# A change to a kernel

A Trainium2 kernel in raw Bass. Each change is traced through the code before it is run; then its result is given, and at the end why.

## The inputs

The reference program's inputs, by name, type and shape:

~~~text
x: float32 [2, 1024, 2048]
ctx_4096: float32 [2, 2048, 2048]
L0_xattn_x1_scale: float32 [1]
L0_xattn_x1_zp: float32 [1]
L0_xattn_x2_scale: float32 [1]
L0_xattn_x2_zp: float32 [1]
L0_ffn_weight_q3: int8 [131072, 12]
L0_ffn_weight_norm: float32 [131072, 1]
L0_ffn_bias: float32 [2048]
~~~

## The kernel

This version passes the check below. Parts that the changes do not touch are left out, as marked.

~~~python
import concourse.bass as bass
from concourse import mybir
from contextlib import ExitStack
P = 128
B, M, D = 2, 1024, 2048
N = 512
NC = D // N
T = D // P
RT = M // P
NT = B * RT
I = 4
G = NT // I
H1 = B * NC * RT // I
GROUP = 32
BYTES = D * 3 // 8
BP = BYTES // P
EPS = 1e-5
RSQRT_SEED = float(0x5F3759DF)
ROUND = 12582912.0
NEWTON = 3
XL = 7 + 3 * NEWTON
COPIES = 32
YL = 7 + 3 * NEWTON
UNITS = T // 2
WPREP = 3
DVE_SUMS = WPREP + 1
def build(nc, x, ctx, s1, z1, s2, z2, wq, wn, bias, out):
    fp32, fp16, i32, i16, u8 = (mybir.dt.float32, mybir.dt.float16, mybir.dt.int32,
                                mybir.dt.int16, mybir.dt.uint8)
    ALU = mybir.AluOpType
    ACT = mybir.ActivationFunctionType
    AX = mybir.AxisListType
    x_rows = x.rearrange("b m n -> (b m) n")
    out_rows = out.rearrange("b m n -> (b m) n")
    x1_rows = nc.dram_tensor("x1_scratch", [NT * P, D], fp32, kind="Internal").ap()
    stack = ExitStack()
    with stack:
        def sb(name, shape, dt):
            return stack.enter_context(nc.sbuf_tensor(name, shape, dt))
        def sem(name):
            return stack.enter_context(nc.semaphore(name))
        W = sb("W", [P, NC, 2, T, N], fp16)
        u2 = W[:, 1]
        def u1T_rows(b, r, half):
            rows_ = W[:, NC - 1 - b].rearrange("p a t n -> p (a t n)")
            if half is None:
                return rows_[:, bass.ds(r * D, D)]
            return rows_[:, bass.ds(r * D + half * (D // 2), D // 2)]
# ... lines 49 to 59 left out
        def y_parts(g, i):
            return full_h if isinstance(g, int) and g == 0 and i % 2 == 1 else rows
        resid = sb("resid", [P, I, N], fp32)
        misc = sb("misc", [P, D], fp32)
# ... lines 64 to 96 left out
        acc = [stack.enter_context(nc.psum_tensor(f"acc{i}", [P, N], fp32)) for i in range(I)]
        tpA = stack.enter_context(nc.psum_tensor("tpA", [P, 2 * N], fp16))
        tpB = stack.enter_context(nc.psum_tensor("tpB", [P, 2 * N], fp16))
        tp = [tpA, tpB]
        psC = stack.enter_context(nc.psum_tensor("psC", [P, N], fp32))
        tpW = stack.enter_context(nc.psum_tensor("tpW", [P, 2 * N], fp16))
# ... lines 103 to 122 left out
        ctx_rounded = sem("ctx_rounded")
        u2_ready = sem("u2_ready")
        col_link = sem("col_link")
        colpart_ready = sem("colpart_ready")
# ... lines 127 to 158 left out
        def tiles_before(h, i):
            return I * h + i + 1
        @block.sync
        def _(sp):
            def load_resid(h, i):
                if h < H1:
                    s, j = h // 2, h % 2
                    n, c = RT * (s // NC) + I * j + i, s % NC
                    src = x_rows[n * P:(n + 1) * P, c * N:(c + 1) * N]
                else:
                    g, c = (h - H1) // NC, (h - H1) % NC
                    src = x1_rows[(I * g + i) * P:(I * g + i + 1) * P, c * N:(c + 1) * N]
                if h > 0:
                    sp.wait_ge(stored[i], 16 * h)
                sp.dma_start(resid[:, i], src).then_inc(resid_loaded[i], 16)
            def load_ahead(h, i):
                if i == 0:
                    load_resid(h, 3)
                elif h + 1 < H1 + G * NC:
                    load_resid(h + 1, i - 1)
            def store_x1(h, i):
                s, j = h // 2, h % 2
                n, c = RT * (s // NC) + I * j + i, s % NC
                sp.wait_ge(tile_done, tiles_before(h, i))
                sp.dma_start(x1_rows[n * P:(n + 1) * P, c * N:(c + 1) * N], resid[:, i]).then_inc(stored[i], 16)
            def load_y0(i):
                if i == 0:
                    sp.wait_ge(acc_ready, RT * NC)
                    for n in range(I):
                        sp.wait_ge(stored[n], 16 * RT)
                sp.dma_start(y0_in[:, i], x1_rows[i * P:(i + 1) * P, :]).then_inc(y0_loaded[i], 16)
            def load_x1(g, i):
                y = g * I + i
                if isinstance(g, int) and g == 1 and i < 2:
                    sp.wait_ge(wl_ready, NC * UNITS)
                else:
                    sp.wait_ge(yl_ready, y - 1)
                sp.dma_start(y_in[i % 2], x1_rows[bass.ds(y * P, P), :]).then_inc(x1_loaded[i % 2], 16)
            def load_weights(c):
                if isinstance(c, int) and c == 0:
                    sp.wait_ge(amax_ready, 1)
                else:
                    sp.wait_ge(code_link, 16 * c)
                sp.dma_start(bytes_in, wq_chunks[:, bass.ds(c * NC, NC), :]).then_inc(bytes_loaded, 16)
                sp.dma_start(norms_in[:, :, :], wn_chunks[:, bass.ds(c * NC, NC), :]).then_inc(norms_loaded, 16)
# ... lines 204 to 215 left out
            def next_x(m):
                sp.wait_ge(x_rounded, m - 3)
                sp.dma_start(x_in[:, m % 4], x_rows[m * P:(m + 1) * P, :]).then_inc(x_loaded[m % 4], 16)
# ... lines 219 to 243 left out
            def step2(g, c, last_c, last_g, weights=False):
# ... lines 245 to 247 left out
                for i in range(I):
# ... lines 249 to 257 left out
                    elif last_c:
                        n, cc, j, hh = g * I + (I + i - 1), 0, i - 1, h + 1
                    else:
                        n, cc, j, hh = g * I + (i - 1), c + 1, i - 1, h + 1
                    if not (last_g and last_c and i > 0):
# ... lines 263 to 272 left out
                load_x1(g + 1, 1)
                with sp.Fori(0, NC - 1) as c:
                    step2(g, c, False, False)
                step2(g, NC - 1, True, False)
            with sp.Fori(0, NC - 1) as c:
                step2(G - 1, c, False, True)
            step2(G - 1, NC - 1, True, True)
            for i in range(I):
                sp.wait_ge(stored[i], 16 * (H1 + G * NC))
        @block.gpsimd
        def _(pool):
            pool.memset(ones_h[:, :], 1.0).then_inc(const_set, 1)
            pool.memset(ident_h[:, :], 0.0).then_inc(ident_clear, 1)
            pool.memset(ident_f[:, :], 0.0).then_inc(ident_clear, 1)
            pool.wait_ge(ident_clear, 2)
            for m in (ident_h, ident_f):
                pool.affine_select(out=m[:, :], in_=m[:, :], compare_op=ALU.not_equal, fill=1.0, base=0,
                                   pattern=[[-1, P]], channel_multiplier=1).then_inc(const_set, 1)
            pool.wait_ge(amax_ready, 1)
            pool.partition_all_reduce(gmax, amax, P, bass.bass_isa.ReduceOp.max).then_inc(gmax_ready, 1)
        @block.scalar
        def _(act):
            def load_ctx(v):
                b, c, q = v // 16, v // 4 % NC, v % 4
                load_ctx_at(2 + v % 2, b * D + q * 4 * P, c * N)
            def load_ctx_at(slot, row, col):
                src = ctx_rows[bass.ds(row, 4 * P), bass.ds(col, N)]
                act.dma_start(ctx_in[:, slot].rearrange("p (t n) -> p t n", t=4),
                              src.rearrange("(t p) n -> p t n", p=P)).then_inc(ctx_loaded[slot], 16)
            def load_x(pair, a):
                slot = 2 * (pair % 2) + a
                act.dma_start(x_in[:, slot], x_rows[(pair * 2 + a) * P:(pair * 2 + a + 1) * P, :]).then_inc(x_loaded[slot], 16)
            def round_ctx(vp, a):
                v = vp * 2 + a
                if isinstance(vp, int) and vp < 2:
                    slot = (v + 2) % 4
                    act.wait_ge(ctx_loaded[slot], 16)
                else:
                    slot = 2 + a
                    act.wait_ge(ctx_loaded[slot], vp * 16)
                if not (isinstance(v, int) and v == 0):
                    act.wait_ge(u2_ready, v)
                act.activation(ctx_q, ctx_in[:, slot], ACT.Relu, bias=par[:, 3:4], scale=inv2).then_inc(ctx_rounded, 1)
            def round_x(pair, a, load):
                m, slot = pair * 2 + a, 2 * (pair % 2) + a
                act.wait_ge(x_loaded[slot], 16 * (pair // 2 + 1))
                act.wait_ge(xstat_link, pair * XL + XL)
                if not (isinstance(m, int) and m == 0):
                    act.wait_ge(u1_ready, m)
                act.activation(x_q, x_in[:, slot], ACT.Relu, bias=small[:, 6, a:a + 1],
                               scale=small[:, 5, a:a + 1]).then_inc(x_rounded, 1)
                if load is not None:
                    act.wait_ge(x_rounded, m + 1)
                    load_x(load, a)
            def transposed_x(pair, slot, b):
                m = pair * 2 + slot
                for a in range(2):
                    act.wait_ge(u1T_done, m * 2 + (a + 1))
                    act.activation(u1T_rows(b, m - RT * b, a), tp[a][:, :], ACT.Copy).then_inc(u1T_ready, 1)
            def shift_rows(s):
                act.wait_ge(colsum_done, s + 1)
                act.activation(shift, psC[0:2 * COPIES, :], ACT.Copy, scale=d1c[0:2 * COPIES]).then_inc(shift_high, 1)
            def weights_prep(c):
                act.wait_ge(normsT_done, c + 1)
                act.wait_ge(bytesT_done, c + 1)
                act.wait_ge(wscale_link, 5)
                act.activation(scaled, psC[:, :], ACT.Copy, scale=wscale).then_inc(scaled_ready, 1)
                for w, (bank, half) in enumerate(((tpB, 0), (tpW, 1))):
                    act.activation(words[:, w].bitcast(fp32), bank[:, half * N:(half + 1) * N], ACT.Copy,
                                   scale=65536.0).then_inc(top_ready, 1)
            def weights_high(n, c, t, src):
                act.wait_ge(wf_ready, n + 1)
                act.activation(W[:, c, 0, bass.ds(t, 2), :], src, ACT.Copy).then_inc(wh_ready, 1)
            def y_high(g, i):
                y = g * I + i
                if isinstance(g, int) and g == 0:
                    src = y0_in[:, i]
                    act.wait_ge(y0_loaded[i], 16)
                else:
                    src = y_in[i % 2]
                    act.wait_ge(x1_loaded[i % 2], g * 32 + (16 * (i // 2) - 16))
                if isinstance(g, int) and g == 0:
                    act.wait_ge(ystat_link, YL)
                else:
                    act.wait_ge(ystat_link, y * YL - 2 * YL)
                if not (isinstance(g, int) and g == 0):
                    act.wait_ge(yT_done, y * 4 - 2)
                    act.wait_ge(yl_ready, y)
                elif y >= 2:
                    act.wait_ge(yT_done, y * 4 - 6)
                    act.wait_ge(yl_ready, y - 1)
                else:
                    act.wait_ge(u1T_done, 2 * NT)
                    act.wait_ge(u2_ready, 4 * B * NC)
                act.activation(y_parts(g, i)[:, 0], src, ACT.Identity, bias=small[:, 6, i:i + 1],
                               scale=small[:, 5, i:i + 1]).then_inc(yh_ready, 1)
            def transposed_y(y, i, part):
                for a in range(2):
                    act.wait_ge(yT_done, y * 4 + (2 * part + a + 1))
                    act.activation(yT[:, i, part, a * T // 2:(a + 1) * T // 2, :].rearrange("p t m -> p (t m)"),
                                   tpy[2 * part + a], ACT.Copy).then_inc(yT_ready, 1)
            ctx_rows = ctx.rearrange("b k n -> (b k) n")
            def ctx_unit(v):
                round_ctx(v // 2, v % 2)
                act.wait_ge(ctx_rounded, v + 1)
                load_ctx(v + 2)
            act.wait_ge(par_loaded, 64)
            act.activation(warm, par[:, 0:1], ACT.Relu)
            act.wait_ge(drv_ready, 1)
            round_ctx(0, 0)
            round_x(0, 0, None)
            round_ctx(0, 1)
            round_x(0, 1, None)
            transposed_x(0, 0, 0)
            transposed_x(0, 1, 0)
            round_x(1, 0, None)
            round_ctx(1, 0)
            round_x(1, 1, None)
            round_ctx(1, 1)
            shift_rows(0)
            transposed_x(1, 0, 0)
            transposed_x(1, 1, 0)
            round_x(2, 0, 4)
            round_x(2, 1, 4)
            ctx_unit(4)
            transposed_x(2, 0, 0)
            transposed_x(2, 1, 0)
            ctx_unit(5)
            round_x(3, 0, 5)
            round_x(3, 1, 5)
            transposed_x(3, 0, 0)
            transposed_x(3, 1, 0)
            ctx_unit(6)
            round_x(4, 0, 6)
            ctx_unit(7)
            round_x(4, 1, 6)
            for s in range(1, B * NC - 1):
                shift_rows(s)
                def step(j):
                    h = j + 2 * s
                    def ctx_step(a):
                        round_ctx(h + 2, a)
                        if isinstance(j, int):
                            if h + 3 >= 2 * B * NC:
                                return
                            now = nxt = (h + 3) // 2
                        else:
                            now, nxt = s + 1, s + 2
                        act.wait_ge(ctx_rounded, h * 2 + (a + 5))
                        row = [b * D + q * 4 * P for b, q in ((now // NC, 2 + a), (nxt // NC, a))]
                        col = [n % NC * N for n in (now, nxt)]
                        load_ctx_at(2 + a, j * (row[1] - row[0]) + row[0] if now != nxt else row[(h + 3) % 2 == 0],
                                    j * (col[1] - col[0]) + col[0])
                    ctx_step(0)
                    if s in (1, 2):
                        transposed_x(h + 2, 0, 1)
                        if h < 5:
                            round_x(h + 3, 0, h + 5 if h < 3 else None)
                        transposed_x(h + 2, 1, 1)
                    ctx_step(1)
                    if s in (1, 2) and h < 5:
                        round_x(h + 3, 1, h + 5 if h < 3 else None)
                    if s == 2 and j == 1:
                        weights_prep(0)
                    if s >= WPREP:
                        n = j + 2 * (s - WPREP)
                        weights_high(n, 0, n * 2, wf)
                if s in (1, 2, B * NC - 2):
                    for j in range(2):
                        step(j)
                else:
                    with act.Fori(0, 2) as j:
                        step(j)
            shift_rows(B * NC - 1)
            y_high(0, 0)
            act.wait_ge(shift_ready, B * NC)
            act.wait_ge(ctx_rounded, 4 * B * NC)
            y_high(0, 1)
            for i in range(I):
                transposed_y(i, i, 0)
                if i < I - 2:
                    y_high(0, i + 2)
                transposed_y(i, i, 1)
            def next_group(g):
                y_high(g + 1, 0)
                for i in range(I):
                    act.wait_ge(acc_ready, g * (I * NC) + (I * (H1 + NC - 1) + i + 1))
                    transposed_y(g * I + (I + i), i, 0)
                    if i < I - 1:
                        y_high(g + 1, i + 1)
                    transposed_y(g * I + (I + i), i, 1)
            def chunk_high(c):
                with act.Fori(0, UNITS // 2) as w:
                    for a in range(2):
                        weights_high(w * 2 + (c * UNITS + a), c, w * 4 + 2 * a, wf2[:, a])
            weights_prep(1)
            act.wait_ge(acc_ready, I * H1)
            chunk_high(1)
            with act.Fori(2, NC) as c:
                weights_prep(c)
                chunk_high(c)
            next_group(0)
            with act.Fori(1, G - 1) as g:
                next_group(g)
        @block.vector
        def _(dve):
            TS, TT, STT = nc.vector.tensor_scalar, nc.vector.tensor_tensor, nc.vector.scalar_tensor_tensor
            def rsqrt(cols, signal, base):
                v, y, t = small[:, 0, cols], small[:, 1, cols], small[:, 2, cols]
                TS(y.bitcast(i32), v.bitcast(i32), -0.5, RSQRT_SEED, ALU.mult, ALU.add).then_inc(signal, 1)
                for k in range(NEWTON):
                    dve.wait_ge(signal, base + (3 * k + 1))
                    TT(t, y, y, ALU.mult).then_inc(signal, 1)
                    dve.wait_ge(signal, base + (3 * k + 2))
                    STT(t, t, -0.5, v, ALU.mult, ALU.mult).then_inc(signal, 1)
                    dve.wait_ge(signal, base + (3 * k + 3))
                    STT(y, t, 1.5, y, ALU.add, ALU.mult).then_inc(signal, 1)
                dve.wait_ge(signal, base + (3 * NEWTON + 1))
            def x_partial(pair, a):
                slot = 2 * (pair % 2) + a
                dve.wait_ge(x_loaded[slot], 16 * (pair // 2 + 1))
                for c in range(NC):
                    last = nc.vector.bn_stats(bn_x[:, a, c, :], x_in[:, slot, c * N:(c + 1) * N])
                if a == 1:
                    last.then_inc(xstat_link, 1)
            def x_scale(pair):
                base = pair * XL
                if not (isinstance(pair, int) and pair == 0):
                    dve.wait_ge(x_rounded, pair * 2)
                dve.wait_ge(xstat_link, base + 1)
                nc.vector.memset(small[:, 4, :], EPS)
                for a in range(2):
                    last = nc.vector.bn_aggr(mv_x[:, a, :], bn_x[:, a].rearrange("p c k -> p (c k)"))
                last.then_inc(xstat_link, 1)
                dve.wait_ge(xstat_link, base + 2)
                TT(small[:, 0, 0:2], mv_x[:, :, 1], small[:, 4, 0:2], ALU.add).then_inc(xstat_link, 1)
                dve.wait_ge(xstat_link, base + 3)
                rsqrt(slice(0, 2), xstat_link, base + 3)
                TS(small[:, 5, 0:2], small[:, 1, 0:2], inv1, None, ALU.mult).then_inc(xstat_link, 1)
                dve.wait_ge(xstat_link, base + (5 + 3 * NEWTON))
                TT(small[:, 3, 0:2], mv_x[:, :, 0], small[:, 5, 0:2], ALU.mult).then_inc(xstat_link, 1)
                dve.wait_ge(xstat_link, base + (6 + 3 * NEWTON))
                TS(small[:, 6, 0:2], small[:, 3, 0:2], -1.0, par[:, 1:2], ALU.mult, ALU.add).then_inc(xstat_link, 1)
            def take_x(pair, slot):
                m = pair * 2 + slot
                dve.wait_ge(x_rounded, m + 1)
                if not (isinstance(m, int) and m < 2):
                    dve.wait_ge(u1T_done, m * 2 - 2)
                TS(rows[:, slot], x_q, 255.0, c1, ALU.min, ALU.subtract).then_inc(u1_ready, 1)
            def take_ctx(vp, slot, s, q):
                dve.wait_ge(ctx_rounded, vp * 2 + (slot + 1))
                if s >= 2:
                    dve.wait_ge(acc_ready, RT * (s - 1))
                TS(u2[:, s % 2, bass.ds(q * 4, 4), :], ctx_q.rearrange("p (t n) -> p t n", t=4),
                   255.0, c2, ALU.min, ALU.subtract).then_inc(u2_ready, 1)
            def sum_ctx(s, j):
                n = j + 2 * (s - DVE_SUMS)
                dve.wait_ge(u2_ready, s * 4 + (j * 2 + 2))
                if not (isinstance(n, int) and n == 0):
                    dve.wait_ge(colpart_ready, n)
                TT(coltmp, u2[:, s % 2, bass.ds(j * 8, 4), :], u2[:, s % 2, bass.ds(j * 8 + 4, 4), :],
                   ALU.add).then_inc(col_link, 1)
                dve.wait_ge(col_link, n * 2 + 1)
                TT(coltmp[:, 0:2], coltmp[:, 0:2], coltmp[:, 2:4], ALU.add).then_inc(col_link, 1)
                dve.wait_ge(col_link, n * 2 + 2)
                if s > DVE_SUMS:
                    dve.wait_ge(colsum_done, s)
                TT(colpart[:, j, :], coltmp[:, 0], coltmp[:, 1], ALU.add).then_inc(colpart_ready, 1)
            def shift_low(s):
                low = slice(COPIES, 2 * COPIES)
                dve.wait_ge(shift_high, s + 1)
                STT(shift[low], psC[low, :], d1c[low], shift[low], ALU.mult, ALU.subtract).then_inc(shift_ready, 1)
            def row_sums(b):
                dve.wait_ge(rowsum_done, RT * (b + 1))
                nc.vector.tensor_copy(rowsum[:, RT * b:RT * (b + 1)], sums[:, RT * b:RT * (b + 1)]).then_inc(rowsum_ready, 1)
            def finish_x1(h, i):
                dve.wait_ge(resid_loaded[i], h * 16 + 16)
                dve.wait_ge(acc_ready, h * I + (i + 1))
                STT(resid[:, i], acc[i][:, :], s12, resid[:, i], ALU.mult, ALU.add).then_inc(tile_done, 1)
            def y_partial(src, i, last_one):
                for c in range(NC):
                    last = nc.vector.bn_stats(bn_1[:, i, c, :], src[:, c * N:(c + 1) * N])
                if last_one:
                    last.then_inc(ystat_link, 1)
            def y_scale(tiles, base):
                cols = slice(tiles[0], tiles[-1] + 1)
                dve.wait_ge(ystat_link, base + 1)
                nc.vector.memset(small[:, 4, :], EPS)
                for i in tiles:
                    last = nc.vector.bn_aggr(mv_1[:, i, :], bn_1[:, i].rearrange("p c k -> p (c k)"))
                last.then_inc(ystat_link, 1)
                dve.wait_ge(ystat_link, base + 2)
                TT(small[:, 0, cols], mv_1[:, cols, 1], small[:, 4, cols], ALU.add).then_inc(ystat_link, 1)
                dve.wait_ge(ystat_link, base + 3)
                rsqrt(cols, ystat_link, base + 3)
                TT(small[:, 3, cols], mv_1[:, cols, 0], small[:, 1, cols], ALU.mult).then_inc(ystat_link, 1)
                nc.vector.tensor_copy(small[:, 5, cols], small[:, 1, cols]).then_inc(ystat_link, 1)
                dve.wait_ge(ystat_link, base + (6 + 3 * NEWTON))
                TS(small[:, 6, cols], small[:, 3, cols], -1.0, None, ALU.mult).then_inc(ystat_link, 1)
            def y_stats(g, i):
                dve.wait_ge(x1_loaded[i % 2], g * 32 + (16 * (i // 2) - 16))
                y_partial(y_in[i % 2], i, True)
                y_scale((i,), g * (I * YL) + (i - 3) * YL)
            def take_y(g, i):
                y = g * I + i
                dve.wait_ge(yh_ready, y + 1)
                src = y0_in[:, i] if isinstance(g, int) and g == 0 else y_in[i % 2]
                TS(src, src, small[:, 5, i:i + 1], small[:, 6, i:i + 1], ALU.mult, ALU.add).then_inc(y_ready, 1)
                dve.wait_ge(y_ready, y + 1)
                if not (isinstance(g, int) and g == 0):
                    dve.wait_ge(yT_done, y * 4)
                elif y >= 2:
                    dve.wait_ge(yT_done, y * 4 - 4)
                parts = y_parts(g, i)
                TT(parts[:, 1], src, parts[:, 0], ALU.subtract).then_inc(yl_ready, 1)
            def weights_in(c):
                dve.wait_ge(norms_loaded, c * 16 + 16)
                if not (isinstance(c, int) and c == 0):
                    dve.wait_ge(normsT_done, c)
                nc.vector.tensor_copy(
                    norms_2[:, :, :].rearrange("p o (k two) -> p (o k) two", two=2),
                    norms_in[:, :, :].rearrange("p o k -> p (o k)").unsqueeze(2).to_broadcast(
                        [P, NC * D // GROUP, 2])).then_inc(norms2_ready, 1)
                dve.wait_ge(bytes_loaded, c * 16 + 16)
                if not (isinstance(c, int) and c == 0):
                    dve.wait_ge(wl_ready, c * UNITS)
                nc.vector.tensor_copy(bytes_h, bytes_in).then_inc(bytesh_ready, 1)
            def weights_words(c):
                for w, (mid, low) in enumerate(((tpA[:, N:2 * N], tpA[:, 0:N]), (tpW[:, 0:N], tpB[:, N:2 * N]))):
                    dve.wait_ge(top_ready, c * 2 + 2)
                    wordf = words[:, w].bitcast(fp32)
                    STT(wordf, mid, 256.0, wordf, ALU.mult, ALU.add).then_inc(word_link, 1)
                    dve.wait_ge(word_link, c * 4 + (2 * w + 1))
                    STT(words[:, w], low, 1.0, wordf, ALU.mult, ALU.add).then_inc(word_link, 1)
            def weights_unit(n, c, word):
                dve.wait_ge(word_link, c * 4 + 4)
                if not (isinstance(n, int) and n == 0):
                    dve.wait_ge(wl_ready, n)
                    dve.wait_ge(code_link, n * 2)
                TS(codes[:, 0], words[:, word], 7, None, ALU.bitwise_and)
                TS(codes[:, 1], words[:, word], 3, 7, ALU.logical_shift_right, ALU.bitwise_and).then_inc(code_link, 1)
                dve.wait_ge(code_link, n * 2 + 1)
                TS(words[:, word], words[:, word], 6, None, ALU.logical_shift_right).then_inc(code_link, 1)
                dve.wait_ge(scaled_ready, c + 1)
                STT(wf, codes, -3.5, scaled.unsqueeze(1).to_broadcast([P, 2, N]), ALU.add, ALU.mult).then_inc(wf_ready, 1)
            def weights_low(n, c, t, src):
                dve.wait_ge(wh_ready, n + 1)
                TT(W[:, c, 1, bass.ds(t, 2), :], src, W[:, c, 0, bass.ds(t, 2), :], ALU.subtract).then_inc(wl_ready, 1)
# ... lines 621 to 634 left out
            def link(ins):
                links[0] += 1
                ins.then_inc(drv_link, 1)
                dve.wait_ge(drv_link, links[0])
            dve.wait_ge(par_loaded, 64)
            nc.vector.reciprocal(inv1, par[:, 0:1])
            nc.vector.reciprocal(inv2, par[:, 2:3])
            link(TT(s12, par[:, 0:1], par[:, 2:3], ALU.mult))
            for c_, z_ in ((c1, par[:, 1:2]), (c2, par[:, 3:4])):
                link(TS(c_, z_, 0.0, 255.0, ALU.max, ALU.min))
                link(TS(c_, c_, ROUND, None, ALU.add))
                link(TS(c_, c_, ROUND, None, ALU.subtract))
            TT(d2, c2, par[:, 3:4], ALU.subtract)
            link(TT(d1, c1, par[:, 1:2], ALU.subtract))
            TS(kd1, d1, float(D), None, ALU.mult)
            TT(s12d2, s12, d2, ALU.mult)
            TS(d1c, d1, 1.0 / COPIES, None, ALU.mult).then_inc(drv_ready, 1)
            dve.wait_ge(drv_ready, 1)
            x_partial(0, 0)
            x_partial(0, 1)
            x_scale(0)
            take_ctx(0, 0, 0, 0)
            take_x(0, 0)
            x_partial(1, 0)
            take_ctx(0, 1, 0, 1)
            take_x(0, 1)
            x_partial(1, 1)
            x_scale(1)
            take_x(1, 0)
            take_ctx(1, 0, 0, 2)
            x_partial(2, 0)
            take_x(1, 1)
            take_ctx(1, 1, 0, 3)
            x_partial(2, 1)
            x_scale(2)
            for s in range(B * NC):
                b, c = s // NC, s % NC
                shift_low(s)
                if s == WPREP:
                    weights_words(0)
                if s == NC + 1:
                    row_sums(1)
                def step(j):
                    h = j + 2 * s
                    def tile(i):
                        finish_x1(h, i)
                    n = j + 2 * (s - WPREP)
                    if s == 0 and j == 0:
                        tile(0)
                        take_x(2, 0)
                        tile(1)
                        x_partial(3, 0)
                        take_x(2, 1)
                        x_partial(3, 1)
                        take_ctx(2, 0, 1, 0)
                        x_scale(3)
                        take_ctx(2, 1, 1, 1)
                        tile(2)
                        take_x(3, 0)
                        x_partial(4, 0)
                        tile(3)
                        take_x(3, 1)
                        x_partial(4, 1)
                        x_scale(4)
                    elif s == 0:
                        tile(0)
                        take_ctx(3, 0, 1, 2)
                        tile(1)
                        take_x(4, 0)
                        take_ctx(3, 1, 1, 3)
                        tile(2)
                        x_partial(5, 0)
                        take_x(4, 1)
                        x_partial(5, 1)
                        tile(3)
                        x_scale(5)
                    elif s in (1, 2):
                        tile(0)
                        take_ctx(h + 2, 0, s + 1, j * 2)
                        if h == 5:
                            weights_in(0)
                        if h < 4:
                            x_partial(h + 4, 0)
                        tile(1)
                        if h < 5:
                            take_x(h + 3, 0)
                        take_ctx(h + 2, 1, s + 1, j * 2 + 1)
                        if h < 4:
                            x_partial(h + 4, 1)
                        tile(2)
                        if h < 5:
                            take_x(h + 3, 1)
                        tile(3)
                        if h < 4:
                            x_scale(h + 4)
                    elif s < B * NC - 1:
                        tile(0)
                        take_ctx(h + 2, 0, s + 1, j * 2)
                        if s > NC:
                            i = h - 2 * (NC + 1)
                            dve.wait_ge(y0_loaded[i], 16)
                            y_partial(y0_in[:, i], i, i == I - 1)
                        tile(1)
                        take_ctx(h + 2, 1, s + 1, j * 2 + 1)
                        sum_ctx(s + 1, j)
                        tile(2)
                        weights_unit(n, 0, (s - WPREP) // 2)
                        tile(3)
                        weights_low(n, 0, n * 2, wf)
                        if s == B * NC - 2 and j == 1:
                            y_scale(range(I), 0)
                    else:
                        for i in range(I):
                            tile(i)
                            if (j, i) in ((0, 0), (0, 2), (1, 0), (1, 1)):
                                take_y(0, 2 * j + (i + 1) // 2)
                            if (j, i) == (1, 2):
                                weights_in(1)
                if s < WPREP or s > NC:
                    for j in range(2):
                        step(j)
                else:
                    with dve.Fori(0, 2) as j:
                        step(j)
                if s == 0:
                    row_sums(0)
                    dve.wait_ge(normsall_loaded, 16)
                    nc.vector.tensor_reduce(out=amax, in_=norms_all, axis=AX.X, op=ALU.max,
                                            apply_absolute_value=True).then_inc(amax_ready, 1)
                if s == 1:
                    dve.wait_ge(gmax_ready, 1)
                    TS(wexp, gmax, 2.0 ** -100, 2.0 ** 100, ALU.max, ALU.min).then_inc(wscale_link, 1)
                    dve.wait_ge(wscale_link, 1)
                    TS(wexp.bitcast(i32), wexp.bitcast(i32), 0x7F800000, None, ALU.bitwise_and).then_inc(wscale_link, 1)
                    dve.wait_ge(wscale_link, 2)
                    nc.vector.reciprocal(wscale, wexp).then_inc(wscale_link, 1)
                    dve.wait_ge(wscale_link, 3)
                    TS(wscale, wscale, 2.0 / 7.0, None, ALU.mult).then_inc(wscale_link, 2)
            dve.wait_ge(rowsum_ready, B)
            TS(rowadd[:, :], rowsum[:, :], kd1, s12d2, ALU.add, ALU.mult).then_inc(rowadd_link, 1)
            dve.wait_ge(rowadd_link, 1)
            dve.wait_ge(bias_loaded, 16)
            def residual(h, i, n, c):
                dve.wait_ge(resid_loaded[i], h * 16 + 16)
                STT(resid[:, i], resid[:, i], rowadd[:, bass.ds(n, 1)], misc[:, bass.ds(c * N, N)],
                    ALU.add, ALU.add).then_inc(resid_ready, 1)
            def finish_out(h, i):
                dve.wait_ge(resid_ready, (h - H1) * I + (i + 1))
                dve.wait_ge(acc_ready, h * I + (i + 1))
                STT(resid[:, i], acc[i][:, :], wexp, resid[:, i], ALU.mult, ALU.add).then_inc(tile_done, 1)
            def step2(g, c):
                h = g * NC + c + H1
                for i in range(I):
                    residual(h, i, g * I + i, c)
                    finish_out(h, i)
            def last_step2(g):
                h = g * NC + (H1 + NC - 1)
                y_stats(g + 1, 2)
                for i in range(I):
                    residual(h, i, g * I + i, NC - 1)
                    finish_out(h, i)
                    if i < I - 1:
                        take_y(g + 1, i + 1)
                    if i == 1:
                        y_stats(g + 1, 3)
            def chunk_step(c):
                h = c + H1
                weights_words(c + 1)
                for u in range(UNITS):
                    weights_unit2(c, u)
                    if u > 0:
                        weights_low(c * UNITS + (UNITS + u - 1), c + 1, 2 * (u - 1), wf2[:, (u - 1) % 2])
                    if u in (2, 4, 7):
                        i = (2, 4, 7).index(u)
                        residual(h, i, i, c)
                        finish_out(h, i)
                weights_low(c * UNITS + (2 * UNITS - 1), c + 1, 2 * (UNITS - 1), wf2[:, 1])
                residual(h, I - 1, I - 1, c)
            with dve.Fori(0, NC - 2) as c:
                chunk_step(c)
                weights_in(c + 2)
                finish_out(c + H1, I - 1)
            chunk_step(NC - 2)
            y_stats(1, 0)
            finish_out(NC - 2 + H1, I - 1)
            take_y(1, 0)
            y_stats(1, 1)
            last_step2(0)
            with dve.Fori(1, G - 1) as g:
                y_stats(g + 1, 0)
                take_y(g + 1, 0)
                y_stats(g + 1, 1)
                with dve.Fori(0, NC - 1) as c:
                    step2(g, c)
                last_step2(g)
            with dve.Fori(0, NC) as c:
                step2(G - 1, c)
        @block.tensor
        def _(pe):
            def transpose_x(pair, slot):
                m = pair * 2 + slot
                pe.wait_ge(u1_ready, m + 1)
                for a in range(2):
                    if not (isinstance(m, int) and m == 0):
                        pe.wait_ge(u1T_ready, m * 2 + (a - 1))
                    for t in range(T // 2):
                        k = a * T // 2 + t
                        last = nc.tensor.transpose(tp[a][:, t * P:(t + 1) * P],
                                                   rows[:, slot, k * P:(k + 1) * P], ident_h[:, :])
                    last.then_inc(u1T_done, 1)
            def transpose_y(g, i):
                y = g * I + i
                for part, ready in enumerate((yh_ready, yl_ready)):
                    pe.wait_ge(ready, y + 1)
                    for a in range(2):
                        if not (isinstance(y, int) and y == 0):
                            pe.wait_ge(yT_ready, y * 4 + (2 * part + a - 3))
                        for t in range(T // 2):
                            k = a * T // 2 + t
                            last = nc.tensor.transpose(tpy[2 * part + a][:, t * P:(t + 1) * P],
                                                       y_parts(g, i)[:, part, k:D:T], ident_h[:, :])
                        last.then_inc(yT_done, 1)
            def transpose_weights(c):
                pe.wait_ge(norms2_ready, c + 1)
                for o in range(NC):
                    last = nc.tensor.transpose(psC[:, o * P:(o + 1) * P], norms_2[:, o, :], ident_f[:, :])
                last.then_inc(normsT_done, 1)
                pe.wait_ge(bytesh_ready, c + 1)
                for k in range(BP):
                    bank, half = ((tpA, 0), (tpA, 1), (tpB, 0), (tpB, 1), (tpW, 0), (tpW, 1))[k]
                    for o in range(NC):
                        last = nc.tensor.transpose(bank[:, half * N + o * P:half * N + (o + 1) * P],
                                                   bytes_h[:, o, k:BYTES:BP], ident_h[:, :])
                last.then_inc(bytesT_done, 1)
            y_turns = ((0, 1), (0, 3), (1, 1), (1, 2))
            def sum_slices(s, q0, q1):
                if s > 0:
                    pe.wait_ge(shift_ready, s)
                if s == WPREP:
                    pe.wait_ge(scaled_ready, 1)
                for t in range(4 * q0, 4 * q1):
                    last = nc.tensor.matmul(psC[:, :], ones_h[:, :], u2[:, s % 2, t, :], start=(t == 0), stop=(t == T - 1))
                if q1 == 4:
                    last.then_inc(colsum_done, 1)
            def sum_columns(s):
                pe.wait_ge(colpart_ready, 2 * (s - DVE_SUMS + 1))
                pe.wait_ge(shift_ready, s)
                for j in range(2):
                    last = nc.tensor.matmul(psC[:, :], ones_h[:, :], colpart[:, j, :], start=(j == 0), stop=(j == 1))
                last.then_inc(colsum_done, 1)
            def slices1(i, s, r, ts):
                for t in ts:
                    nc.tensor.matmul(acc[i][:, :], u1T_rows(s // NC, r, None)[:, t * P:(t + 1) * P],
                                     u2[:, s % 2, t, :], start=(t == 0), stop=False)
            def finish1(i, s, r):
                pe.wait_ge(shift_ready, s + 1)
                nc.tensor.matmul(acc[i][:, :], ones_h[0:2 * COPIES, :], shift, start=False, stop=True).then_inc(acc_ready, 1)
                if s % NC == 0:
                    b = s // NC
                    for t in range(T):
                        last = nc.tensor.matmul(sums[:, bass.ds(RT * b + r, 1)], u1T_rows(b, r, None)[:, t * P:(t + 1) * P],
                                                ones_h[:, 0:1], start=(t == 0), stop=(t == T - 1))
                    last.then_inc(rowsum_done, 1)
            def product1(h, i, s, j):
                b = s // NC
                if s % NC == 0:
                    pe.wait_ge(u1T_ready, (j * I + (RT * b + i + 1)) * 2)
                if not (isinstance(h, int) and h == 0):
                    pe.wait_ge(tile_done, h * I + (i + 1 - I))
                slices1(i, s, j * I + i, range(T))
                if i > 0:
                    if i == 1:
                        finish1(0, s, j * I)
                    finish1(i, s, j * I + i)
            def product2(h, i, y, c, first):
                if first:
                    pe.wait_ge(yT_ready, y * 4 + 4)
                pe.wait_ge(tile_done, h * I + (i + 1 - I))
                for t in range(T):
                    yh, yl = yT[:, i, 0, t, :], yT[:, i, 1, t, :]
                    wh, wl = W[:, c, 0, t, :], W[:, c, 1, t, :]
                    nc.tensor.matmul(acc[i][:, :], yh, wh, start=(t == 0), stop=False)
                    nc.tensor.matmul(acc[i][:, :], yh, wl, start=False, stop=False)
                    last = nc.tensor.matmul(acc[i][:, :], yl, wh, start=False, stop=(t == T - 1))
                last.then_inc(acc_ready, 1)
            pe.wait_ge(const_set, 3)
            for a in range(2):
                transpose_x(0, a)
            for q in range(4):
                pe.wait_ge(u2_ready, q + 1)
                sum_slices(0, q, q + 1)
                for i in range(2):
                    if q == 0:
                        pe.wait_ge(u1T_ready, 2 * i + 2)
                    slices1(i, 0, i, range(4 * q, 4 * q + 4))
            for a in range(2):
                transpose_x(1, a)
            for i in range(2):
                finish1(i, 0, i)
            for i in range(2):
                product1(0, 2 + i, 0, 0)
                transpose_x(2, i)
            for i in range(I):
                product1(1, i, 0, 1)
                if i < 2:
                    transpose_x(3, i)
            for s in range(1, B * NC):
                pe.wait_ge(u2_ready, 4 * (s + 1))
                if s < DVE_SUMS:
                    sum_slices(s, 0, 4)
                else:
                    sum_columns(s)
                if s == NC:
                    pe.wait_ge(word_link, 4)
                def step(j):
                    h = j + 2 * s
                    for i in range(I):
                        if s == WPREP - 1 and j == 1 and i == I - 1:
                            pe.wait_ge(shift_ready, WPREP)
                            pe.wait_ge(u1T_ready, 2 * NT)
                            pe.wait_ge(rowsum_ready, 1)
                            transpose_weights(0)
                        product1(h, i, s, j)
                        if s in (1, 2) and i < 2:
                            transpose_x(h + 2, i)
                        if s == B * NC - 1 and (j, i) in y_turns:
                            if i == 1 and j == 0:
                                pe.wait_ge(rowsum_ready, B)
                                pe.wait_ge(shift_ready, B * NC)
                            transpose_y(0, y_turns.index((j, i)))
                if s in (1, 2, B * NC - 1):
                    for j in range(2):
                        step(j)
                else:
                    with pe.Fori(0, 2) as j:
                        step(j)
            def step2(g, c, first=False):
                for i in range(I):
                    product2(g * NC + c + H1, i, g * I + i, c, first)
            def last_step2(g):
                for i in range(I):
                    product2(g * NC + (H1 + NC - 1), i, g * I + i, NC - 1, False)
                    transpose_y(g + 1, i)
            def chunk_products(c):
                pe.wait_ge(wl_ready, c * UNITS + UNITS)
                for i in range(I):
                    product2(c + H1, i, i, c, True)
            pe.wait_ge(yT_ready, 4 * I)
            transpose_weights(1)
            chunk_products(0)
            with pe.Fori(1, NC - 1) as c:
                pe.wait_ge(word_link, c * 4 + 4)
                transpose_weights(c + 1)
                chunk_products(c)
            pe.wait_ge(wl_ready, NC * UNITS)
            pe.wait_ge(word_link, NC * 4)
            last_step2(0)
            with pe.Fori(1, G - 1) as g:
                step2(g, 0, True)
                with pe.Fori(1, NC - 1) as c:
                    step2(g, c)
                last_step2(g)
            step2(G - 1, 0, True)
            with pe.Fori(1, NC) as c:
                step2(G - 1, c)
_INS = ['x', 'ctx_4096', 'L0_xattn_x1_scale', 'L0_xattn_x1_zp', 'L0_xattn_x2_scale', 'L0_xattn_x2_zp',
        'L0_ffn_weight_q3', 'L0_ffn_weight_norm', 'L0_ffn_bias']
def kernel(**inputs):
    import numpy as _np
    import concourse.bacc as _bacc
    from concourse import mybir as _mybir
    from concourse.bass_utils import run_bass_kernel_spmd as _run
    nc = _bacc.Bacc("TRN2", target_bir_lowering=False, num_devices=1)
    arrays, args = {}, []
    for name in _INS:
        a = _np.ascontiguousarray(inputs[name])
        if a.dtype.itemsize == 1:
            a = a.view(_np.int32)
        arrays[f"in_{name}"] = a
        args.append(nc.dram_tensor(f"in_{name}", a.shape, _mybir.dt.from_np(a.dtype), kind="ExternalInput").ap())
    args.append(nc.dram_tensor("out_0", (B, M, D), _mybir.dt.float32, kind="ExternalOutput").ap())
    build(nc, *args)
    r = _run(nc, [arrays], core_ids=[0])
    return r.results[0]["out_0"]
~~~

## The check

Each version is built for the chip and then run in the instruction-level simulator with its race detector on. The run must end, and the outputs must be finite and agree with the reference within bounds. A version can fail by a data race, a semaphore race, a deadlock, NaN or inf, wrong values, a read of memory that it has not written, or a refusal by the build. The simulator fills memory that was never written with NaN and refuses most reads of bytes that still belong to an earlier tile.

## Change 1, to the kernel above

~~~diff
--- before.py
+++ after.py
@@ -363,7 +363,8 @@
                     act.wait_ge(yl_ready, y - 1)
                 else:
                     act.wait_ge(u1T_done, 2 * NT)
-                    act.wait_ge(u2_ready, 4 * B * NC)
+                    if i == 1:
+                        act.wait_ge(u2_ready, 4 * B * NC)
                 act.activation(y_parts(g, i)[:, 0], src, ACT.Identity, bias=small[:, 6, i:i + 1],
                                scale=small[:, 5, i:i + 1]).then_inc(yh_ready, 1)
             def transposed_y(y, i, part):
@@ -429,6 +430,8 @@
                         if h < 5:
                             round_x(h + 3, 0, h + 5 if h < 3 else None)
                         transposed_x(h + 2, 1, 1)
+                    if s == B * NC - 2 and j == 1:
+                        y_high(0, 0)
                     ctx_step(1)
                     if s in (1, 2) and h < 5:
                         round_x(h + 3, 1, h + 5 if h < 3 else None)
@@ -444,7 +447,6 @@
                     with act.Fori(0, 2) as j:
                         step(j)
             shift_rows(B * NC - 1)
-            y_high(0, 0)
             act.wait_ge(shift_ready, B * NC)
             act.wait_ge(ctx_rounded, 4 * B * NC)
             y_high(0, 1)
@@ -730,25 +732,27 @@
                     elif s < B * NC - 1:
                         tile(0)
                         take_ctx(h + 2, 0, s + 1, j * 2)
-                        if s > NC:
-                            i = h - 2 * (NC + 1)
+                        y_tiles = {2 * NC + 2: (0,), 2 * NC + 3: (1,), 2 * NC + 4: (2, 3)}.get(h, ()) if s > NC else ()
+                        for i in y_tiles:
                             dve.wait_ge(y0_loaded[i], 16)
                             y_partial(y0_in[:, i], i, i == I - 1)
                         tile(1)
                         take_ctx(h + 2, 1, s + 1, j * 2 + 1)
                         sum_ctx(s + 1, j)
+                        if s == B * NC - 2 and j == 1:
+                            take_y(0, 0)
                         tile(2)
                         weights_unit(n, 0, (s - WPREP) // 2)
                         tile(3)
                         weights_low(n, 0, n * 2, wf)
-                        if s == B * NC - 2 and j == 1:
+                        if s == B * NC - 2 and j == 0:
                             y_scale(range(I), 0)
                     else:
                         for i in range(I):
                             tile(i)
-                            if (j, i) in ((0, 0), (0, 2), (1, 0), (1, 1)):
-                                take_y(0, 2 * j + (i + 1) // 2)
-                            if (j, i) == (1, 2):
+                            if (j, i) in ((0, 0), (0, 2), (1, 0)):
+                                take_y(0, 2 * j + i // 2 + 1)
+                            if (j, i) == (1, 1):
                                 weights_in(1)
                 if s < WPREP or s > NC:
                     for j in range(2):
@@ -866,7 +870,7 @@
                         last = nc.tensor.transpose(bank[:, half * N + o * P:half * N + (o + 1) * P],
                                                    bytes_h[:, o, k:BYTES:BP], ident_h[:, :])
                 last.then_inc(bytesT_done, 1)
-            y_turns = ((0, 1), (0, 3), (1, 1), (1, 2))
+            y_turns = ((0, 0), (0, 2), (1, 0), (1, 2))
             def sum_slices(s, q0, q1):
                 if s > 0:
                     pe.wait_ge(shift_ready, s)
@@ -958,7 +962,7 @@
                         if s in (1, 2) and i < 2:
                             transpose_x(h + 2, i)
                         if s == B * NC - 1 and (j, i) in y_turns:
-                            if i == 1 and j == 0:
+                            if i == 0 and j == 0:
                                 pe.wait_ge(rowsum_ready, B)
                                 pe.wait_ge(shift_ready, B * NC)
                             transpose_y(0, y_turns.index((j, i)))
~~~

### Trace

1. Hunks in order.
- `y_high`: for g=0, i=0 the wait `u2_ready >= 4*B*NC` = 32 goes; i=1 keeps it.
- ACT loop: `y_high(0, 0)` now runs at s=6, j=1, between `ctx_step(0)` and `ctx_step(1)`.
- ACT tail: the old call after `shift_rows(7)` goes.
- DVE s=5,6: statistics of y0 tiles at h=10 (0), 11 (1), 12 (2,3), 13 (none). `y_scale` moves to the end of h=12. `take_y(0,0)` sits in h=13 after `sum_ctx`.
- DVE s=7: `take_y` 1, 2, 3 at (0,0), (0,2), (1,0); `weights_in(1)` at (1,1).
- PE: `y_turns` is (0,0), (0,2), (1,0), (1,2). The bank-release waits move to (0,0).

2. Statistics count. Tile 3 is still last, so `last_one` fires once, at h=12: `ystat_link`=1. `bn_aggr` gives 2 and the EPS add 3. `rsqrt` adds 1+9, giving 13. The multiply, copy and final TS give 14, 15, 16. YL is 7+9=16, so `act.wait_ge(ystat_link, YL)` waits for the last write of `small[:, 6]`. `bn_1` tiles 0..2 precede tile 3 in the DVE stream. The Trainium skill's Vector page warns that the drain does not protect a same-engine read after write. Tiles 0 and 1 have many waited instructions behind them. Tiles 2 and 3 end with the increment that `y_scale` awaits, on a strict FIFO engine, as the four-slice sequence of one tile already does.

3. Can ACT reach and leave `y_high(0,0)`? At h=13, `ctx_step(0)` runs `round_ctx(15,0)`, v=30, needing `u2_ready >= 30`, which DVE gives at h=12 by `take_ctx(14,1)`. `y_high(0,0)` then needs `ystat_link` 16, from the end of DVE's h=12. Before that end stands `weights_low(6)`, needing `wh_ready >= 7`; ACT supplies it at j=0 after `wf_ready >= 7` from `weights_unit(6)`. No cycle there. Had `u2_ready >= 32` stayed, the value would need `ctx_step(1)` behind it on the same queue; the `if i == 1` removes that loop.

4. DVE h=13: `take_ctx(15,0)` needs `ctx_rounded` 31, given before `y_high`. `take_ctx(15,1)` needs 32, given by `ctx_step(1)` after `y_high`, whose `u2_ready >= 31` is already available. Then `take_y(0,0)` needs `yh_ready >= 1`, issued before that rounding. Then `weights_unit(7)` lets ACT run `weights_high(7)`. The chain moves forward.

5. Is `rows` free at h=13? `take_x` wrote it and PE's `transpose_x` read it last; `act.wait_ge(u1T_done, 2 * NT)` is 32, all of them. DVE's write of `rows[:, 1]` follows `yh_ready`, carrying that order. Could `rows` share bytes with `ctx_q`, `coltmp` or `colpart`? The declarations are left out. The printed code keeps `shift_ready`, `ctx_rounded` and `u2_ready` for i=1, which uses `full_h`. The old i=0 call stood after `shift_rows(7)` and `u2_ready` 32, so the printed lines do not rule out an overlay. This remains the open risk.

6. In-place `src` in `take_y(0,0)`: ACT's read of `y0_in[:, 0]` ends before `yh_ready`, and tile 0's bn_stats reads lie before `y_scale`. The scalar operands in `small` 5 and 6 are covered by ystat 16 through ACT. `y_ready >= 1` separates the TS from the subtract.

7. `y0_loaded[3]` is now needed at h=12 before `tile(1)`. `load_y0(0)` needs only `acc_ready` 32 and stores of h=0..7, so data can exist by h=8. SP's issue point is in the left-out lines; a placement behind tile stores of h=12 would deadlock, but nothing printed shows that.

8. PE at s=7, (0,0): after `product1(14,0)`, whose slices leave `acc[0]` open, come `rowsum_ready >= 2` (DVE, s=5) and `shift_ready >= 8`. The latter needs `colsum_done` 8 from `sum_columns(7)`, already issued, then ACT's `shift_rows(7)` and DVE's `shift_low(7)`. ACT gets there after `weights_high(7)`, DVE after h=13; neither needs acc[0] of h=14. The transposes go to `tpy`, whose declaration is left out. The printed allocation has eight whole-bank tensors, four of them acc, and the two waits match release of sums and psC. On that reading the open acc[0] group keeps its written bits: the PSUM page says a start clears only its own bank and quadrants. Older reads of tpA, tpB and tpW are covered by `u1T_ready` 32 and `word_link` 4.

9. Handshake by value. y=0: `yh_ready` 1 and `yl_ready` 1 exist from h=13; yT_done reaches 4. ACT runs `y_high(0,1)` (full_h, all old waits), then `transposed_y(0,0,0)`, then `y_high(0,2)` needing yT_done 2 and yl 1. DVE: `tile(0)` needs `acc_ready` 57 from `finish1(0)` inside PE's i=1, after the transposes; then `take_y(0,1)` gives yl 2. PE at (0,2) transposes y=1, needing yT_ready 1..4. ACT's first two transposed parts supply them without waiting on y=1.

10. y=2: DVE `take_y(0,2)` after tile 2 of h=14 needs yh 3 and yT_done 4, both met. PE at (1,0) needs yl 3 and yT_ready up to 8. ACT's `y_high(0,3)` between needs yT_done 6 and yl 2, met by y=1 at (0,2). y=3: `take_y(0,3)` follows tile 0 of h=15, whose `finish1(0)` lies after PE's y=2 transposes; it needs yh 4 and yT_done 8. PE takes y=3 at (1,2), with yT_ready 9..12 coming from y=2. The DVE indices are 0+0+1, 0+1+1, 2+0+1 = 1, 2, 3, each once.

11. `weights_in(1)` after tile 1: `normsT_done` 1 and `wl_ready` 8 are already met. `load_weights(1)` awaits `code_link` 16, reached at h=13 (8 units, two each). SP's issue place is left out. The old placement had no wait on the last transposes of y either, so `bytes_h` gains no new overlap with `rows` or `full_h`.

12. Weighing: every printed counter closes and the removed wait is the one that would have locked ACT. The riskiest access is ACT's early write of `rows[:, 0]` at s=6, closed for the printed readers by `act.wait_ge(u1T_done, 2 * NT)`. An unseen overlay or a late SP issue would turn it into a race or a hang. The forecast is a pass.

Verdict before the run: it passes the check (chance of passing: 77 in 100).

### Result

The version passed the check.

## Why change 1 passed

A near version deadlocked:

~~~text
DeadlockException: Deadlock detected!
simulate(): machine quiescent with 6 timeline(s) still parked — deadlock:
  Core 0: ACT waits for DVE, DVE waits for ACT.
  The program has branches, so an instruction said to be still to come may never run.
  Core 0: ACT is stuck at I-1292 (Activation, kernel.py:367): u2_ready (Sem135) is 31 and must be >= 32. DVE I-2703 (TensorScalarPtr, kernel.py:527) would add 1, but comes 1 instruction after I-2702, where DVE is stuck.
[cut]
~~~

From that version to this one:

~~~diff
--- before.py
+++ after.py
@@ -364,5 +364,6 @@
                 else:
                     act.wait_ge(u1T_done, 2 * NT)
-                    act.wait_ge(u2_ready, 4 * B * NC)
+                    if i == 1:
+                        act.wait_ge(u2_ready, 4 * B * NC)
                 act.activation(y_parts(g, i)[:, 0], src, ACT.Identity, bias=small[:, 6, i:i + 1],
                                scale=small[:, 5, i:i + 1]).then_inc(yh_ready, 1)
~~~

The likeliest place to break was ACT's queue at s=6, j=1. There `y_high(0, 0)` stands between `ctx_step(0)` and `ctx_step(1)`.

By then `ctx_step(0)` has rounded v=30, so `ctx_rounded` reaches 31. DVE's `take_ctx(15, 0)` brings `u2_ready` to 31. The 32nd increment comes from `take_ctx(15, 1)`, which first waits for `ctx_rounded` 32. Only `ctx_step(1)` supplies that, and it lies behind `y_high(0, 0)` on the same queue.

The near version kept `act.wait_ge(u2_ready, 4 * B * NC)` for i=0, and its message shows this ring: `u2_ready` "is 31 and must be >= 32", with DVE I-2703 one instruction past I-2702, where DVE is stuck. The message does not print what I-2702 waits for. By the code it is likely the `ctx_rounded` wait of `take_ctx(15, 1)`.

`if i == 1:` removes the wait from the early call and keeps it for i=1, which is issued after the loop. The early call keeps `act.wait_ge(u1T_done, 2 * NT)`, 32, which orders its write of `rows[:, 0]` after PE's last transposes of x. The deciding rule comes from the code: a wait must not need an increment that depends on a later instruction of the waiter's own in-order queue.

The trace in hindsight. The forecast was right. Step 3 decided it: it found that a retained `u2_ready >= 32` would need `ctx_step(1)` "behind it on the same queue", the ring that the near run reports. Steps 4, 9 and 10 recount correctly.



Steps 5, 7, 8 and 11 touched left-out lines: what shares bytes with `rows`, `full_h` and `bytes_h`, where SP issues `load_y0` and `load_weights`, and what `tpy` names. The pass settles, for the simulator, that no race or hang arises from them; it shows nothing about the chip, where this was not run.

To carry over. When a call moves earlier in one engine's queue, trace each of its waits to the increment that meets it, and check that this increment does not depend on an instruction now behind the call. When a wait is then dropped, check which remaining wait still orders the call's write after the earlier readers of that buffer.
